# A change to a kernel

A Trainium2 kernel in raw Bass for eight cores. Each change is traced through the code before it is run; then its result is given, and at the end why.

## The inputs

From the reference program:

~~~python
kernel_name = 'mk_flamingo_gated_d1_seqx_r4_6cda47'
~~~

The reference program's inputs, by name, type and shape, before any split over the cores:

~~~text
x: float32 [16, 256, 512]
ctx_2048: float32 [16, 256, 512]
g_xattn: float32 [1]
g_ffn: float32 [1]
L0_xattn_time_decay: float32 [512]
L0_xattn_time_first: float32 [512]
L0_ffn_gate_w: float32 [8, 512]
L0_ffn_wd: float32 [8, 128, 512]
L0_ffn_bd: float32 [8, 128]
L0_ffn_wu: float32 [8, 512, 128]
L0_ffn_bu: float32 [8, 512]
L0_ffn_ws_d: float32 [128, 512]
L0_ffn_bs_d: float32 [128]
L0_ffn_ws_u: float32 [512, 128]
L0_ffn_bs_u: float32 [512]
~~~

## The kernel

This version passes the check below. Parts that the changes do not touch are left out, as marked.

~~~python
import numpy as np
import concourse.bass as bass
from concourse import mybir
from contextlib import ExitStack
B, T, C = 16, 256, 512
NE, BOT = 8, 128
P = 128
CORES = 8
ROWS = B * T // CORES
NT = ROWS // P
TILES_PER_SEQ = T // P
NC = C // P
NH = NE + 1
NG, PER_G = 3, 3
GROUP_H = PER_G * BOT
GROUP = [NE + GROUP_H, GROUP_H, GROUP_H]
GROUP_AT = [0, NC * GROUP[0], NC * (GROUP[0] + GROUP[1])]
WD_COLS = NC * sum(GROUP)
SLOT = P + 1
KB = 64
SPLIT_UP = 3
EPS = 1e-5
O_ID = 0
O_TD = O_ID + P
O_TF = O_TD + NC
O_GX = O_TF + NC
O_IOTA = O_GX + 2
N_SMALL = O_IOTA + NE
def build(nc, x, ctx, smalls, bias_up, bias_down, w_down, w_up, out):
    F32, F32R, U32 = mybir.dt.float32, mybir.dt.float32r, mybir.dt.uint32
    ACT = mybir.ActivationFunctionType
    ALU = mybir.AluOpType
    EXP_TANH, LN_EXP, GELU_TANH = "exp_and_others", "natural_log_exp_and_others", "gelu_and_others"
# ... lines 34 to 37 left out
    with stack:
        def sb(name, shape, dt=F32):
            return stack.enter_context(nc.sbuf_tensor(name, shape, dt))
        def ps(name, shape):
            return stack.enter_context(nc.psum_tensor(name, shape, F32))
        def sem(name):
            return stack.enter_context(nc.semaphore(name))
# ... lines 45 to 50 left out
        bu_raw = sb("bu_raw", [KB, C])
        bu = sb("bu", [P, C], F32R)
        bd_raw = sb("bd_raw", [NH, BOT])
        bd_hi, bd_lo = sb("bd_hi", [NH, BOT], F32R), sb("bd_lo", [NH, BOT], F32R)
        bd = sb("bd", [P, sum(GROUP)], F32R)
        pm = sb("pm", [P, P], F32R)
        sm = sb("sm", [P, N_SMALL])
# ... lines 58 to 66 left out
        act_h = sb("act_h", [P, NG, PER_G, BOT])
# ... lines 68 to 71 left out
        rate, decay = sb("rate", [P, NC]), sb("decay", [P, NC])
        s_old, s_new = sb("s_old", [P, NC]), sb("s_new", [P, NC])
        th2, tg = sb("th2", [P, 2]), sb("tg", [P, 2])
        mhalf = sb("mhalf", [P, 1])
        bn1, mv1 = sb("bn1", [P, NT, 6]), sb("mv1", [P, NT, 2])
        ve1, rs1, nm1 = sb("ve1", [P, NT]), sb("rs1", [P, NT]), sb("nm1", [P, NT])
        bn2, mv2 = sb("bn2", [P, NT, 6]), sb("mv2", [P, NT, 2])
        ve2, rs2 = sb("ve2", [P, NT]), sb("rs2", [P, NT])
        lg, top = sb("lg", [P, NT, NE]), sb("top", [P, NT, 8])
        topi = sb("topi", [P, NT, 8], U32)
        gap, th = sb("gap", [P, NT]), sb("th", [P, NT])
        first, both = sb("first", [P, NT, NE]), sb("both", [P, NT, 2, NE])
        share = sb("share", [P, NT, NH])
# ... lines 85 to 94 left out
        def wd_pair(w, g, half):
            at, n = GROUP_AT[g] + 2 * half * GROUP[g], 2 * GROUP[g]
            return w[:, at:at + n]
# ... lines 98 to 100 left out
        HALVES, WHOLE = [(0, 2), (2, NC)], [(0, NC)]
        PARTS = [HALVES] + [WHOLE] * (NT - 1)
        CUTS = [HALVES] * NT
        def count_to(of, t, part=-1):
            before = sum(len(q) for q in of[:t])
            return before + (len(of[t]) if part < 0 else part + 1)
        def parts_to(t, part=-1):
            return count_to(PARTS, t, part)
        def cuts_to(t, part=-1):
            return count_to(CUTS, t, part)
        def low_to(t, g):
            return NG * (t - SPLIT_UP) + g + 1
        small_in, bu_in, bd_in = sem("small_in"), sem("bu_in"), sem("bd_in")
# ... lines 114 to 122 left out
        bu_zero, bu_hi_done, bu_done = sem("bu_zero"), sem("bu_hi_done"), sem("bu_done")
        bd_zero, bd_hi_done, bd_lo_done, bd_done = sem("bd_zero"), sem("bd_hi_done"), sem("bd_lo_done"), sem("bd_done")
        pm_done, comb_zero, parts_zero = sem("pm_done"), sem("comb_zero"), sem("parts_zero")
        u_split, tanh_done, tg_done = sem("u_split"), sem("tanh_done"), sem("tg_done")
        decay_step, scales_done, decay_row_done = sem("decay_step"), sem("scales_done"), sem("decay_row_done")
        row_zero = sem("row_zero")
        mhalf_done, share0_done = sem("mhalf_done"), sem("share0_done")
        bn1_done, mv1_done, ve1_done = sem("bn1_done"), sem("mv1_done"), sem("ve1_done")
        rs1_done, nm1_done = sem("rs1_done"), sem("nm1_done")
        p_done, pT_half = sem("p_done"), sem("pT_half")
        pv_done, pT_done = sem("pv_done"), sem("pT_done")
        sc_done, carry_done, scan_done, nd_done = sem("sc_done"), sem("carry_done"), sem("scan_done"), sem("nd_done")
        ln_done, r0_done, dr_done, r1_done = sem("ln_done"), sem("r0_done"), sem("dr_done"), sem("r1_done")
        y_done, yT_done, x1_done = sem("y_done"), sem("yT_done"), sem("x1_done")
        bn2_done, mv2_done, ve2_done = sem("bn2_done"), sem("mv2_done"), sem("ve2_done")
        rs2_done = sem("rs2_done")
        norm_done, normT_done = sem("norm_done"), sem("normT_done")
        n_hi_done, n_lo_done = sem("n_hi_done"), sem("n_lo_done")
        down_done, gate_step, th_done = sem("down_done"), sem("gate_step"), sem("th_done")
        parts_step, combT_sb = sem("parts_step"), sem("combT_sb")
        gelu_done, scale_done, hT_done = sem("gelu_done"), sem("scale_done"), sem("hT_done")
        h_out_done, h_lo_done = sem("h_out_done"), sem("h_lo_done")
        up_done, fin_done = sem("up_done"), sem("fin_done")
        GS = 8
        block = stack.enter_context(nc.Block())
        @block.sync
        def _(sp):
            def load_x(t):
                sp.dma_start(xs[:, t, :], x_d[t]).then_inc(x_in[t], 16)
            def load_ctx(t):
                sp.dma_start(cv[:, t, :], ctx_d[t]).then_inc(ctx_in[t], 16)
            def load_down(g):
                at = slice(GROUP_AT[g], GROUP_AT[g] + NC * GROUP[g])
                sp.dma_start(wd_raw[:, at], w_down[:, at]).then_inc(wd_in[g], 16)
            def load_up(g):
                at = slice(PER_G * g, PER_G * (g + 1))
                sp.dma_start(wu_raw[:, at, :].rearrange("p n c -> p (n c)"),
                             w_up[:, PER_G * g * C:PER_G * (g + 1) * C]).then_inc(wu_in[g], 16)
            load_x(0)
            sp.dma_start(sm[:, :], smalls).then_inc(small_in, 16)
            load_ctx(0)
            load_x(1)
            load_ctx(1)
            sp.dma_start(bd_raw[:, :], bias_down).then_inc(bd_in, 16)
            load_down(0)
            sp.dma_start(bu_raw[:, :], bias_up).then_inc(bu_in, 16)
            load_down(2)
            load_x(2)
            load_down(1)
            load_ctx(2)
            load_up(0)
            load_up(1)
            sp.wait_ge(down_done, NG)
            load_up(2)
            load_x(3)
            load_ctx(3)
            for t in range(NT):
                sp.wait_ge(fin_done, t + 1)
                sp.dma_start(out_d[t], xs[:, t, :]).then_inc(out_done[t], 16)
            for t in range(NT):
                sp.wait_ge(out_done[t], 16)
        @block.tensor
        def _(pe):
            def keep_warm(n):
                for _ in range(n):
                    nc.tensor.matmul(up_ps[:, 0:P], ident, ident, start=True, stop=True)
            def front_part(t, half, k):
                src = (cv, pk)[k]
                for c in (2 * half, 2 * half + 1):
                    last = nc.tensor.transpose(front_ps[:, c, k, :], src[:, t, c * P:(c + 1) * P], ident)
                return last
            def transpose_first():
                for half in range(2):
                    pe.wait_ge(p_done, half + 1)
                    front_part(0, half, 1)
                for half in range(2):
                    pe.wait_ge(pv_done, half + 1)
                    front_part(0, half, 0).then_inc(pT_done, 1)
            def transpose_front(t, half):
                pe.wait_ge(nd_done, NC * (t - 1) + 2 * half + 2)
                pe.wait_ge(pv_done, parts_to(t))
                front_part(t, half, 1)
                front_part(t, half, 0).then_inc(pT_done, 1)
            def transpose_y(t):
                if t >= 1:
                    pe.wait_ge(gelu_done, NG * (t - 1) + 2)
                for part, (a, b) in enumerate(CUTS[t]):
                    pe.wait_ge(y_done, cuts_to(t, part))
                    for c in range(a, b):
                        last = nc.tensor.transpose(down_ps[:, 1, c * P:(c + 1) * P], nd[:, t % 2, c, 0, 0:P], ident)
                last.then_inc(yT_done, 1)
            def transpose_normed(t):
                pe.wait_ge(norm_done, t + 1)
                if t >= 1:
                    pe.wait_ge(gelu_done, NG * (t - 1) + 3)
                for c in range(NC):
                    last = nc.tensor.transpose(down_ps[:, 2, c * P:(c + 1) * P], normed[:, c * P:(c + 1) * P], ident)
                last.then_inc(normT_done, 1)
# ... lines 221 to 238 left out
            def down_low(t, g):
# ... lines 240 to 251 left out
                if t == 0 and g == 0:
                    pe.wait_ge(bd_done, 32)
                    pe.wait_ge(pm_done, 2)
                add_bias(g)
            def transpose_h(t, g):
                j = NG * t + g
                pe.wait_ge(scale_done, j + 1)
                if j >= 2:
                    pe.wait_ge(h_out_done, j - 1)
                    if (j - 2) // NG >= SPLIT_UP:
                        pe.wait_ge(h_lo_done, low_to((j - 2) // NG, (j - 2) % NG))
                for i in range(PER_G):
                    last = nc.tensor.transpose(hT_ps[:, j % 2, i * P:(i + 1) * P], act_h[:, g, i, :], ident)
                last.then_inc(hT_done, 1)
            def transpose_shares(t):
                pe.wait_ge(parts_step, 2 * t + 2)
                pe.wait_ge(h_out_done, NG * t + 1)
                if t >= SPLIT_UP:
                    pe.wait_ge(h_lo_done, low_to(t, 0))
                nc.tensor.transpose(hT_ps[0:KB, t % 2, GROUP_H:GROUP_H + P],
                                    parts[:, t, :, :].rearrange("p k e -> p (k e)").bitcast(F32),
                                    ident)
# ... lines 274 to 290 left out
            def up(t, g):
# ... lines 292 to 307 left out
                for i in at:
                    last = nc.tensor.matmul(up_ps[:, :], h_hi[:, i, :], wu_lo[:, i, :], start=False,
                                            stop=(i == NH - 1))
                last.then_inc(up_done, 1)
            pe.wait_ge(small_in, 16)
            keep_warm(4)
            transpose_first()
            keep_warm(26)
            transpose_y(0)
# ... lines 317 to 319 left out
            down_high(0, 0)
            down_high(0, 1)
            down_low(0, 0)
            transpose_front(1, 0)
            transpose_front(1, 1)
            down_low(0, 1)
            down_high(0, 2)
            down_low(0, 2)
            transpose_h(0, 1)
            for i in range(PER_G):
                up_plain(0, i)
            transpose_shares(0)
            transpose_h(0, 2)
            up_plain(0, 3)
            up_plain(0, 4)
            transpose_y(1)
            for i in range(5, 8):
                up_plain(0, i)
            transpose_normed(1)
            up_plain(0, 8)
            for t in range(1, NT):
                for g in range(NG):
                    if g == 1 and t + 1 < NT:
                        transpose_front(t + 1, 0)
                        transpose_front(t + 1, 1)
                    down_high(t, g)
                    down_low(t, g)
                transpose_h(t, 1)
                if t < SPLIT_UP:
                    for i in range(PER_G):
                        up_plain(t, i)
                    transpose_shares(t)
                    transpose_h(t, 2)
                    up_plain(t, 3)
                    up_plain(t, 4)
                    transpose_y(t + 1)
                    for i in range(5, 8):
                        up_plain(t, i)
                    transpose_normed(t + 1)
                    up_plain(t, 8)
                else:
                    up(t, 0)
                    transpose_shares(t)
                    transpose_h(t, 2)
                    if t + 1 < NT:
                        transpose_y(t + 1)
                    up(t, 1)
                    if t + 1 < NT:
                        transpose_normed(t + 1)
                    up(t, 2)
        @block.scalar
        def _(act):
            def exp_k(t):
                act.wait_ge(nm1_done, t + 1)
                for a, b in PARTS[t]:
                    nc.scalar.activation(pk[:, t, a * P:b * P], xs[:, t, a * P:b * P], ACT.Exp,
                                         bias=nm1[:, t:t + 1], scale=rs1[:, t:t + 1]).then_inc(p_done, 1)
            def decay_rows(half):
                at = slice(2 * half, 2 * half + 2)
                nc.scalar.activation(decay_row[:, at, :, 1:SLOT],
                                     decay[:, at].unsqueeze(2).unsqueeze(3).to_broadcast([P, 2, 2, P]),
                                     ACT.Copy).then_inc(decay_row_done, 1)
            def scan_copy(t, half):
                if t >= 2:
                    act.wait_ge(y_done, cuts_to(t - 2))
                    act.wait_ge(carry_done, t)
                act.wait_ge(pT_done, 2 * t + half + 1)
                for c in (2 * half, 2 * half + 1):
                    nc.scalar.activation(nd[:, t % 2, c, :, 1:SLOT], front_ps[:, c, :, :],
                                         ACT.Copy, scale=s_old[:, c:c + 1]).then_inc(sc_done, 1)
            def reciprocals(t, part):
                a, b = CUTS[t][part]
                act.wait_ge(nd_done, NC * t + b)
                if t >= 2:
                    act.wait_ge(y_done, cuts_to(t - 2))
                nc.scalar.activation(recip[:, t % 2, a:b, :], nd[:, t % 2, a:b, 1, 0:P], ACT.Ln).then_inc(ln_done, 1)
                act.wait_ge(ln_done, cuts_to(t, part))
                nc.scalar.activation(recip[:, t % 2, a:b, :], recip[:, t % 2, a:b, :], ACT.Exp,
                                     scale=-1.0).then_inc(r0_done, 1)
            def norm_hi(t):
                act.wait_ge(normT_done, t + 1)
                if t >= 1:
                    act.wait_ge(down_done, NG * t)
                for a, b in PARTS[t]:
                    nc.scalar.activation(n_hi[:, a:b, :].rearrange("p c n -> p (c n)"),
                                         down_ps[:, 2, a * P:b * P], ACT.Copy).then_inc(n_hi_done, 1)
            def gelu(t, g):
                j = NG * t + g
                act.wait_ge(down_done, j + 1)
                if t >= 1:
                    act.wait_ge(hT_done, j - NG + 1)
                if g == 0:
                    act.wait_ge(gate_step, GS * t + 1)
                at = GROUP[g] - GROUP_H
                nc.scalar.activation(act_h[:, g, :, :].rearrange("p i b -> p (i b)"), down_ps[:, g, at:at + GROUP_H],
                                     ACT.Gelu).then_inc(gelu_done, 1)
            def gate_tanh(t):
                act.wait_ge(gate_step, GS * t + 3)
                nc.scalar.activation(th[:, t:t + 1], gap[:, t:t + 1], ACT.Tanh, scale=-0.5).then_inc(th_done, 1)
            def h_out(t, g):
                j = NG * t + g
                act.wait_ge(hT_done, j + 1)
                to = h_all if t < SPLIT_UP else h_hi
                if t not in (0, SPLIT_UP):
                    act.wait_ge(up_done, j - NG + 1)
                nc.scalar.activation(to[:, PER_G * g:PER_G * (g + 1), :].rearrange("p i n -> p (i n)"),
                                     hT_ps[:, j % 2, 0:GROUP_H], ACT.Copy).then_inc(h_out_done, 1)
            def shares_copy(t):
                act.wait_ge(hT_done, NG * t + NG)
                if t >= 1:
                    act.wait_ge(up_done, NG * t)
                else:
                    act.wait_ge(comb_zero, 1)
                nc.scalar.activation(combT[0:KB, :], hT_ps[0:KB, t % 2, GROUP_H:GROUP_H + P],
                                     ACT.Copy).then_inc(combT_sb, 1)
            def down_high(g, half):
                act.wait_ge(wd_in[g], 16)
                nc.scalar.activation(wd_pair(wd_hi, g, half), wd_pair(wd_raw, g, half),
                                     ACT.Copy).then_inc(wd_hi_done[g], 1)
            def down_negate(g, half):
                nc.scalar.activation(wd_pair(wd_lo, g, half), wd_pair(wd_raw, g, half),
                                     ACT.Copy, scale=-1.0).then_inc(wd_neg_done, 1)
            def place_bias(k, half, ready):
                act.wait_ge(ready, 1)
                nc.scalar.dma_start(bd[k:k + 1, NE:].rearrange("o (n b) -> o n b", b=BOT).bitcast(F32),
                                    half[:, :].bitcast(F32)).then_inc(bd_done, 16)
            def up_high(i):
                act.wait_ge(wu_in[i // PER_G], 16)
                nc.scalar.activation(wu_hi[:, i, :], wu_raw[:, i, :], ACT.Copy).then_inc(wu_hi_done, 1)
            def up_negate(i):
                act.wait_ge(wu_in[i // PER_G], 16)
                nc.scalar.activation(wu_lo[:, i, :], wu_raw[:, i, :], ACT.Copy, scale=-1.0).then_inc(wu_neg_done, 1)
            nc.scalar.preload_act_table_set(EXP_TANH)
            act.wait_ge(small_in, 16)
            nc.scalar.activation(th2[:, :], sm[:, O_GX:O_GX + 2], ACT.Tanh).then_inc(tanh_done, 1)
            nc.scalar.preload_act_table_set(LN_EXP)
            exp_k(0)
            nc.scalar.activation(rate[:, :], sm[:, O_TD:O_TD + NC], ACT.Exp).then_inc(decay_step, 1)
            act.wait_ge(u_split, 2)
            nc.scalar.activation(s_old[:, :], s_old[:, :], ACT.Exp, scale=-1.0).then_inc(scales_done, 1)
            act.wait_ge(decay_step, 1)
            nc.scalar.activation(decay[:, :], rate[:, :], ACT.Exp, scale=-1.0).then_inc(decay_step, 1)
            nc.scalar.activation(s_new[:, :], s_new[:, :], ACT.Exp).then_inc(scales_done, 1)
            act.wait_ge(decay_step, 2)
            decay_rows(0)
            act.wait_ge(scales_done, 1)
# ... lines 466 to 468 left out
            act.wait_ge(bd_in, 16)
            nc.scalar.activation(bd_hi[:, :], bd_raw[:, :], ACT.Copy).then_inc(bd_hi_done, 1)
            reciprocals(0, 0)
            down_high(0, 0)
            reciprocals(0, 1)
            down_high(0, 1)
            act.wait_ge(bd_zero, 1)
            place_bias(0, bd_hi, bd_hi_done)
            place_bias(1, bd_lo, bd_lo_done)
            act.wait_ge(bu_in, 16)
            act.wait_ge(bu_zero, 1)
            nc.scalar.activation(bu[0:KB, :], bu_raw[:, :], ACT.Copy).then_inc(bu_hi_done, 1)
            down_high(2, 0)
            down_negate(2, 0)
            down_high(2, 1)
# ... lines 484 to 486 left out
            down_high(1, 1)
            exp_k(1)
            nc.scalar.preload_act_table_set(GELU_TANH)
            scan_copy(1, 0)
            scan_copy(1, 1)
            gelu(0, 0)
            gate_tanh(0)
            gelu(0, 1)
            h_out(0, 0)
            gelu(0, 2)
            nc.scalar.preload_act_table_set(LN_EXP)
            h_out(0, 1)
            reciprocals(1, 0)
            reciprocals(1, 1)
            shares_copy(0)
            h_out(0, 2)
            exp_k(2)
            nc.scalar.preload_act_table_set(GELU_TANH)
            norm_hi(1)
            gelu(1, 0)
            gate_tanh(1)
            scan_copy(2, 0)
            scan_copy(2, 1)
            gelu(1, 1)
            h_out(1, 0)
            gelu(1, 2)
            nc.scalar.preload_act_table_set(LN_EXP)
            h_out(1, 1)
            reciprocals(2, 0)
            reciprocals(2, 1)
            up_high(0)
            shares_copy(1)
            h_out(1, 2)
            exp_k(3)
            nc.scalar.preload_act_table_set(GELU_TANH)
            up_negate(0)
            norm_hi(2)
            up_high(1)
            up_negate(1)
            up_high(2)
            gelu(2, 0)
            gate_tanh(2)
            scan_copy(3, 0)
            scan_copy(3, 1)
            up_negate(2)
            gelu(2, 1)
            h_out(2, 0)
            up_high(3)
            gelu(2, 2)
            nc.scalar.preload_act_table_set(LN_EXP)
            h_out(2, 1)
            reciprocals(3, 0)
            reciprocals(3, 1)
            up_negate(3)
            shares_copy(2)
            h_out(2, 2)
            nc.scalar.preload_act_table_set(GELU_TANH)
            up_high(4)
            up_negate(4)
            up_high(5)
            up_negate(5)
            for i in range(6, NH):
                up_high(i)
            norm_hi(3)
            for i in range(6, NH):
                up_negate(i)
            gelu(3, 0)
# ... lines 554 to 561 left out
        def _(dve):
            V = nc.vector
            def measure1(t):
                dve.wait_ge(x_in[t], 16)
                V.bn_stats(bn1[:, t, :], xs[:, t, :]).then_inc(bn1_done, 1)
            def merge1(t):
                dve.wait_ge(bn1_done, t + 1)
                V.bn_aggr(mv1[:, t, :], bn1[:, t, :]).then_inc(mv1_done, 1)
                dve.wait_ge(mv1_done, t + 1)
                V.tensor_scalar(ve1[:, t:t + 1], mv1[:, t, 1:2], EPS, None, ALU.add).then_inc(ve1_done, 1)
            def shift1(t):
                dve.wait_ge(rs1_done, t + 1)
                V.scalar_tensor_tensor(nm1[:, t:t + 1], mv1[:, t, 0:1], -1.0, rs1[:, t:t + 1], ALU.mult,
                                       ALU.mult).then_inc(nm1_done, 1)
            def weigh_ctx(t):
                dve.wait_ge(ctx_in[t], 16)
                for part, (a, b) in enumerate(PARTS[t]):
                    at = slice(a * P, b * P)
                    dve.wait_ge(p_done, parts_to(t, part))
                    V.tensor_tensor(cv[:, t, at], cv[:, t, at], pk[:, t, at], ALU.mult).then_inc(pv_done, 1)
            def carry(t):
                before = nd[:, t % 2, :, :, 0:1]
                if t >= 2:
                    dve.wait_ge(y_done, cuts_to(t - 2))
                if t % TILES_PER_SEQ == 0:
                    V.memset(before, 0.0).then_inc(carry_done, 1)
                else:
                    dve.wait_ge(scan_done, 2 * t)
                    V.tensor_copy(before, nd[:, (t - 1) % 2, :, :, P:SLOT]).then_inc(carry_done, 1)
            def scan(t, half):
                at = slice(2 * half, 2 * half + 2)
                dve.wait_ge(sc_done, NC * t + 2 * half + 2)
                dve.wait_ge(carry_done, t + 1)
                if t == 0:
                    dve.wait_ge(row_zero, 1)
                    dve.wait_ge(decay_row_done, half + 1)
                row = nd[:, t % 2, at, :, :].rearrange("p c k s -> p (c k s)")
                V.tensor_tensor_scan(row, decay_row[:, at, :, :].rearrange("p c k s -> p (c k s)"), row, 0.0,
                                     ALU.mult, ALU.add).then_inc(scan_done, 1)
            def present(t, half):
                dve.wait_ge(scan_done, 2 * t + half + 1)
                if t == 0:
                    dve.wait_ge(scales_done, 2)
                for c in (2 * half, 2 * half + 1):
                    V.scalar_tensor_tensor(nd[:, t % 2, c, :, 0:P], front_ps[:, c, :, :],
                                           s_new[:, c:c + 1], nd[:, t % 2, c, :, 0:P], ALU.mult,
                                           ALU.add).then_inc(nd_done, 1)
            def quotient(t, part):
                a, b = CUTS[t][part]
                r = recip[:, t % 2, a:b, :]
                num, den = nd[:, t % 2, a:b, 0, 0:P], nd[:, t % 2, a:b, 1, 0:P]
                dve.wait_ge(r0_done, cuts_to(t, part))
                V.tensor_tensor(den, den, r, ALU.mult).then_inc(dr_done, 1)
                dve.wait_ge(dr_done, cuts_to(t, part))
                V.scalar_tensor_tensor(r, den, 2.0, r, ALU.subtract, ALU.mult).then_inc(r1_done, 1)
                dve.wait_ge(r1_done, cuts_to(t, part))
                V.tensor_tensor(num, num, r, ALU.mult).then_inc(y_done, 1)
            def residual(t):
                dve.wait_ge(yT_done, t + 1)
                if t == 0:
                    dve.wait_ge(tg_done, 2)
                V.scalar_tensor_tensor(xs[:, t, :], down_ps[:, 1, :], tg[:, 0:1], xs[:, t, :], ALU.mult,
                                       ALU.add).then_inc(x1_done, 1)
            def stats2(t):
                dve.wait_ge(x1_done, t + 1)
                V.bn_stats(bn2[:, t, :], xs[:, t, :]).then_inc(bn2_done, 1)
                dve.wait_ge(bn2_done, t + 1)
                V.bn_aggr(mv2[:, t, :], bn2[:, t, :]).then_inc(mv2_done, 1)
                dve.wait_ge(mv2_done, t + 1)
                V.tensor_scalar(ve2[:, t:t + 1], mv2[:, t, 1:2], EPS, None, ALU.add).then_inc(ve2_done, 1)
            def norm(t):
                dve.wait_ge(rs2_done, t + 1)
                if t >= 1:
                    dve.wait_ge(normT_done, t)
                V.tensor_scalar(normed[:, :], xs[:, t, :], mv2[:, t, 0:1], rs2[:, t:t + 1], ALU.subtract,
                                ALU.mult).then_inc(norm_done, 1)
            def norm_lo(t):
                dve.wait_ge(n_hi_done, parts_to(t))
                if t >= 1:
                    dve.wait_ge(down_done, NG * t)
                V.tensor_tensor(n_lo[:, :, :].rearrange("p c n -> p (c n)"), down_ps[:, 2, :],
                                n_hi[:, :, :].rearrange("p c n -> p (c n)").bitcast(F32),
                                ALU.subtract).then_inc(n_lo_done, 1)
# ... lines 645 to 660 left out
            def shares(t):
                dve.wait_ge(th_done, t + 1)
                dve.wait_ge(gate_step, GS * t + 7)
                V.scalar_tensor_tensor(share[:, t, 1:NH], both[:, t, 1, :], th[:, t:t + 1], both[:, t, 0, :], ALU.mult,
                                       ALU.add).then_inc(gate_step, 1)
            def down_low(g, c):
                dve.wait_ge(wd_hi_done[g], c // 2 + 1)
                V.tensor_tensor(wd_at(wd_lo, g, c), wd_at(wd_raw, g, c), wd_at(wd_hi, g, c).bitcast(F32),
                                ALU.subtract).then_inc(wd_lo_done, 1)
# ... lines 670 to 686 left out
            def finish(t):
                dve.wait_ge(up_done, NG * t + NG)
                V.scalar_tensor_tensor(xs[:, t, :], up_ps[:, :], tg[:, 1:2], xs[:, t, :], ALU.mult,
                                       ALU.add).then_inc(fin_done, 1)
            V.memset(bd[:, :].bitcast(F32), 0.0).then_inc(bd_zero, 1)
            V.memset(combT[:, :].bitcast(F32), 0.0).then_inc(comb_zero, 1)
            V.memset(bu[:, :].bitcast(F32), 0.0).then_inc(bu_zero, 1)
            carry(0)
            measure1(0)
            merge1(0)
            dve.wait_ge(small_in, 16)
            V.tensor_scalar(s_old[:, :], sm[:, O_TF:O_TF + NC], 0.0, None, ALU.max).then_inc(u_split, 1)
            V.tensor_scalar(s_new[:, :], sm[:, O_TF:O_TF + NC], 0.0, None, ALU.min).then_inc(u_split, 1)
            shift1(0)
            dve.wait_ge(tanh_done, 1)
            for k, f in enumerate((-1.0, 0.5)):
                V.tensor_scalar(tg[:, k:k + 1], th2[:, k:k + 1], f, None, ALU.mult).then_inc(tg_done, 1)
            weigh_ctx(0)
            scan(0, 0)
            present(0, 0)
            scan(0, 1)
            present(0, 1)
            quotient(0, 0)
            quotient(0, 1)
            measure1(1)
            residual(0)
            stats2(0)
            merge1(1)
            norm(0)
            shift1(1)
            down_low(0, 0)
            down_low(0, 1)
            norm_lo(0)
            down_low(0, 2)
            down_low(0, 3)
            weigh_ctx(1)
            for c in range(NC):
                down_low(1, c)
            routing(0)
            shares(0)
            scale(0, 0)
            carry(1)
            scan(1, 0)
            present(1, 0)
            scale(0, 1)
            scan(1, 1)
            present(1, 1)
            scale(0, 2)
            quotient(1, 0)
            quotient(1, 1)
            measure1(2)
            residual(1)
            stats2(1)
            merge1(2)
            norm(1)
            shift1(2)
            norm_lo(1)
            weigh_ctx(2)
            finish(0)
            routing(1)
            shares(1)
            scale(1, 0)
            carry(2)
            scan(2, 0)
            present(2, 0)
            scale(1, 1)
            scan(2, 1)
            present(2, 1)
            scale(1, 2)
            measure1(3)
            quotient(2, 0)
            merge1(3)
            quotient(2, 1)
            shift1(3)
            residual(2)
            stats2(2)
            norm(2)
            weigh_ctx(3)
            norm_lo(2)
            finish(1)
            routing(2)
            shares(2)
            scale(2, 0)
            carry(3)
            scan(3, 0)
            present(3, 0)
            scale(2, 1)
            scan(3, 1)
            present(3, 1)
            scale(2, 2)
            quotient(3, 0)
# ... lines 778 to 793 left out
        def _(pool):
            Q = nc.gpsimd
            def rstd1(t):
                pool.wait_ge(ve1_done, t + 1)
                Q.tensor_tensor(rs1[:, t:t + 1], ve1[:, t:t + 1], mhalf[:, :], ALU.pow).then_inc(rs1_done, 1)
            def rstd2(t):
                pool.wait_ge(ve2_done, t + 1)
                Q.tensor_tensor(rs2[:, t:t + 1], ve2[:, t:t + 1], mhalf[:, :], ALU.pow).then_inc(rs2_done, 1)
            def share_parts(t):
                pool.wait_ge(gate_step, GS * t + GS)
                high = parts[:, t, :, 0:NH]
                Q.tensor_copy(high, share[:, t, :].unsqueeze(1).to_broadcast([P, 2, NH])).then_inc(parts_step, 1)
                pool.wait_ge(parts_step, 2 * t + 1)
                Q.tensor_tensor(parts[:, t, 0, NH:2 * NH], share[:, t, :], parts[:, t, 0, 0:NH].bitcast(F32),
                                ALU.subtract).then_inc(parts_step, 1)
            def up_residue(g):
                at = slice(PER_G * g, PER_G * (g + 1))
                raw, lo = (w[:, at, :].rearrange("p n c -> p (n c)") for w in (wu_raw, wu_lo))
                pool.wait_ge(wu_hi_done, PER_G * (g + 1))
                pool.wait_ge(wu_neg_done, PER_G * (g + 1))
                Q.dma_start(lo, raw, accum_op=ALU.add).then_inc(wu_lo_done[g], 16)
            Q.memset(mhalf[:, :], -0.5).then_inc(mhalf_done, 1)
            Q.memset(decay_row[:, :, :, 0:1], 0.0).then_inc(row_zero, 1)
            Q.memset(pm[:, :].bitcast(F32), 0.0).then_inc(pm_done, 1)
            Q.memset(parts[:, :, :, :].bitcast(F32), 0.0).then_inc(parts_zero, 1)
            Q.memset(share[:, :, 0], 2.0).then_inc(share0_done, 1)
            pool.wait_ge(pm_done, 1)
            Q.memset(pm[0:2, :].bitcast(F32), 1.0).then_inc(pm_done, 1)
            pool.wait_ge(mhalf_done, 1)
            rstd1(0)
            pool.wait_ge(bd_hi_done, 1)
            Q.tensor_tensor(bd_lo[:, :], bd_raw[:, :], bd_hi[:, :].bitcast(F32), ALU.subtract).then_inc(bd_lo_done, 1)
            pool.wait_ge(bu_hi_done, 1)
            pool.wait_ge(y_done, cuts_to(0))
            Q.tensor_tensor(bu[KB // 2:KB, :], bu_raw[KB // 2:KB, :], bu[KB // 2:KB, :].bitcast(F32),
                            ALU.subtract).then_inc(bu_done, 1)
            pool.wait_ge(bu_done, 1)
            rstd2(0)
            rstd1(1)
            pool.wait_ge(wd_neg_done, 2)
            at = slice(GROUP_AT[NG - 1], GROUP_AT[NG - 1] + NC * GROUP[NG - 1])
            Q.dma_start(wd_lo[:, at], wd_raw[:, at], accum_op=ALU.add).then_inc(wd_sum_done, 16)
            pool.wait_ge(parts_zero, 1)
            pool.wait_ge(share0_done, 1)
            share_parts(0)
            rstd2(1)
            rstd1(2)
            share_parts(1)
            rstd1(3)
            rstd2(2)
            share_parts(2)
            up_residue(0)
            rstd2(3)
            up_residue(1)
            up_residue(2)
            share_parts(3)
def kernel(x, ctx_2048, g_xattn, g_ffn, L0_xattn_time_decay, L0_xattn_time_first, L0_ffn_gate_w, L0_ffn_wd,
# ... lines 851 to 853 left out
    def a(v):
        return np.asarray(v)
# ... lines 856 to 861 left out
    smalls = np.zeros((P, N_SMALL), np.float32)
# ... lines 863 to 877 left out
    aps = [nc.dram_tensor(name, v.shape, mybir.dt.from_np(v.dtype), kind="ExternalInput").ap()
           for name, v in per_core[0].items()]
    out = nc.dram_tensor("out", (ROWS, C), mybir.dt.float32, kind="ExternalOutput").ap()
# ... lines 881 to 884 left out
~~~

## The check

Each version is built for the chip and then run in the instruction-level simulator with its race detector on. The run must end, and the outputs must be finite and agree with the reference within bounds. A version can fail by a data race, a semaphore race, a deadlock, NaN or inf, wrong values, a read of memory that it has not written, or a refusal by the build. The simulator fills memory that was never written with NaN and refuses most reads of bytes that still belong to an earlier tile. The race detector takes semaphore waits and drains, with what follows from them, as order. Queue order serves between TensorE's matmuls and transposes, except in the row-tile case below; on another engine it does not order a compute instruction's write after an earlier compute instruction's read, whatever the distance. It also counts as data races, when nothing orders them, two engines on one PSUM bank and 32-partition quadrant, reads included; two matmuls from different row tiles of one tiling mode into one bank and quadrant; and two Pool instructions in which different Q7 cores both read or both write the same 16 partitions, the cores being counted from each operand's start partition. A wait on an engine's compute instruction covers its earlier compute instructions. Most reads of SBUF or PSUM bytes last written under another tensor's name are refused, padding included.

## Change 1, to the kernel above

~~~diff
--- before.py
+++ after.py
@@ -19,6 +19,7 @@
 SLOT = P + 1
 KB = 64
 SPLIT_UP = 3
+Y_AFTER, NORM_AFTER = [6, 5, 5], [9, 8, 8]
 EPS = 1e-5
 O_ID = 0
 O_TD = O_ID + P
@@ -72,11 +73,10 @@
         rate, decay = sb("rate", [P, NC]), sb("decay", [P, NC])
         s_old, s_new = sb("s_old", [P, NC]), sb("s_new", [P, NC])
         th2, tg = sb("th2", [P, 2]), sb("tg", [P, 2])
-        mhalf = sb("mhalf", [P, 1])
         bn1, mv1 = sb("bn1", [P, NT, 6]), sb("mv1", [P, NT, 2])
-        ve1, rs1, nm1 = sb("ve1", [P, NT]), sb("rs1", [P, NT]), sb("nm1", [P, NT])
+        rs1, nm1 = sb("rs1", [P, NT]), sb("nm1", [P, NT])
         bn2, mv2 = sb("bn2", [P, NT, 6]), sb("mv2", [P, NT, 2])
-        ve2, rs2 = sb("ve2", [P, NT]), sb("rs2", [P, NT])
+        rs2 = sb("rs2", [P, NT])
         lg, top = sb("lg", [P, NT, NE]), sb("top", [P, NT, 8])
         topi = sb("topi", [P, NT, 8], U32)
         gap, th = sb("gap", [P, NT]), sb("th", [P, NT])
@@ -126,15 +126,15 @@
         u_split, tanh_done, tg_done = sem("u_split"), sem("tanh_done"), sem("tg_done")
         decay_step, scales_done, decay_row_done = sem("decay_step"), sem("scales_done"), sem("decay_row_done")
         row_zero = sem("row_zero")
-        mhalf_done, share0_done = sem("mhalf_done"), sem("share0_done")
-        bn1_done, mv1_done, ve1_done = sem("bn1_done"), sem("mv1_done"), sem("ve1_done")
+        share0_done = sem("share0_done")
+        bn1_done, mv1_done = sem("bn1_done"), sem("mv1_done")
         rs1_done, nm1_done = sem("rs1_done"), sem("nm1_done")
         p_done, pT_half = sem("p_done"), sem("pT_half")
         pv_done, pT_done = sem("pv_done"), sem("pT_done")
         sc_done, carry_done, scan_done, nd_done = sem("sc_done"), sem("carry_done"), sem("scan_done"), sem("nd_done")
         ln_done, r0_done, dr_done, r1_done = sem("ln_done"), sem("r0_done"), sem("dr_done"), sem("r1_done")
         y_done, yT_done, x1_done = sem("y_done"), sem("yT_done"), sem("x1_done")
-        bn2_done, mv2_done, ve2_done = sem("bn2_done"), sem("mv2_done"), sem("ve2_done")
+        bn2_done, mv2_done = sem("bn2_done"), sem("mv2_done")
         rs2_done = sem("rs2_done")
         norm_done, normT_done = sem("norm_done"), sem("normT_done")
         n_hi_done, n_lo_done = sem("n_hi_done"), sem("n_lo_done")
@@ -159,16 +159,15 @@
                 sp.dma_start(wu_raw[:, at, :].rearrange("p n c -> p (n c)"),
                              w_up[:, PER_G * g * C:PER_G * (g + 1) * C]).then_inc(wu_in[g], 16)
             load_x(0)
-            sp.dma_start(sm[:, :], smalls).then_inc(small_in, 16)
             load_ctx(0)
             load_x(1)
             load_ctx(1)
             sp.dma_start(bd_raw[:, :], bias_down).then_inc(bd_in, 16)
             load_down(0)
+            load_x(2)
+            load_down(2)
+            load_down(1)
             sp.dma_start(bu_raw[:, :], bias_up).then_inc(bu_in, 16)
-            load_down(2)
-            load_x(2)
-            load_down(1)
             load_ctx(2)
             load_up(0)
             load_up(1)
@@ -195,14 +194,14 @@
                 for half in range(2):
                     pe.wait_ge(p_done, half + 1)
                     front_part(0, half, 1)
-                for half in range(2):
                     pe.wait_ge(pv_done, half + 1)
                     front_part(0, half, 0).then_inc(pT_done, 1)
-            def transpose_front(t, half):
-                pe.wait_ge(nd_done, NC * (t - 1) + 2 * half + 2)
+            def transpose_front(t):
                 pe.wait_ge(pv_done, parts_to(t))
-                front_part(t, half, 1)
-                front_part(t, half, 0).then_inc(pT_done, 1)
+                for half in range(2):
+                    pe.wait_ge(nd_done, NC * (t - 1) + 2 * half + 2)
+                    front_part(t, half, 1)
+                    front_part(t, half, 0).then_inc(pT_done, 1)
             def transpose_y(t):
                 if t >= 1:
                     pe.wait_ge(gelu_done, NG * (t - 1) + 2)
@@ -310,7 +309,7 @@
                                             stop=(i == NH - 1))
                 last.then_inc(up_done, 1)
             pe.wait_ge(small_in, 16)
-            keep_warm(4)
+            keep_warm(8)
             transpose_first()
             keep_warm(26)
             transpose_y(0)
@@ -320,52 +319,38 @@
             down_high(0, 0)
             down_high(0, 1)
             down_low(0, 0)
-            transpose_front(1, 0)
-            transpose_front(1, 1)
+            transpose_front(1)
             down_low(0, 1)
             down_high(0, 2)
             down_low(0, 2)
             transpose_h(0, 1)
-            for i in range(PER_G):
-                up_plain(0, i)
-            transpose_shares(0)
-            transpose_h(0, 2)
-            up_plain(0, 3)
-            up_plain(0, 4)
-            transpose_y(1)
-            for i in range(5, 8):
-                up_plain(0, i)
-            transpose_normed(1)
-            up_plain(0, 8)
-            for t in range(1, NT):
-                for g in range(NG):
-                    if g == 1 and t + 1 < NT:
-                        transpose_front(t + 1, 0)
-                        transpose_front(t + 1, 1)
-                    down_high(t, g)
-                    down_low(t, g)
-                transpose_h(t, 1)
+            for t in range(NT):
+                if t >= 1:
+                    for g in range(NG):
+                        down_high(t, g)
+                        down_low(t, g)
+                    transpose_h(t, 1)
                 if t < SPLIT_UP:
                     for i in range(PER_G):
                         up_plain(t, i)
                     transpose_shares(t)
                     transpose_h(t, 2)
-                    up_plain(t, 3)
-                    up_plain(t, 4)
+                    for i in range(3, Y_AFTER[t]):
+                        up_plain(t, i)
                     transpose_y(t + 1)
-                    for i in range(5, 8):
+                    up_plain(t, Y_AFTER[t])
+                    if t + 2 < NT:
+                        transpose_front(t + 2)
+                    for i in range(Y_AFTER[t] + 1, NORM_AFTER[t]):
                         up_plain(t, i)
                     transpose_normed(t + 1)
-                    up_plain(t, 8)
+                    for i in range(NORM_AFTER[t], NH):
+                        up_plain(t, i)
                 else:
                     up(t, 0)
                     transpose_shares(t)
                     transpose_h(t, 2)
-                    if t + 1 < NT:
-                        transpose_y(t + 1)
                     up(t, 1)
-                    if t + 1 < NT:
-                        transpose_normed(t + 1)
                     up(t, 2)
         @block.scalar
         def _(act):
@@ -439,26 +424,32 @@
             def down_negate(g, half):
                 nc.scalar.activation(wd_pair(wd_lo, g, half), wd_pair(wd_raw, g, half),
                                      ACT.Copy, scale=-1.0).then_inc(wd_neg_done, 1)
-            def place_bias(k, half, ready):
-                act.wait_ge(ready, 1)
-                nc.scalar.dma_start(bd[k:k + 1, NE:].rearrange("o (n b) -> o n b", b=BOT).bitcast(F32),
-                                    half[:, :].bitcast(F32)).then_inc(bd_done, 16)
+            def scale_h(t, g):
+                j = NG * t + g
+                act.wait_ge(gelu_done, j + 1)
+                act.wait_ge(gate_step, GS * t + GS)
+                for i in range(PER_G):
+                    e = PER_G * g + i
+                    last = nc.scalar.activation(act_h[:, g, i, :], act_h[:, g, i, :], ACT.Copy,
+                                                scale=share[:, t, e:e + 1])
+                last.then_inc(scale_done, 1)
             def up_high(i):
                 act.wait_ge(wu_in[i // PER_G], 16)
                 nc.scalar.activation(wu_hi[:, i, :], wu_raw[:, i, :], ACT.Copy).then_inc(wu_hi_done, 1)
             def up_negate(i):
                 act.wait_ge(wu_in[i // PER_G], 16)
                 nc.scalar.activation(wu_lo[:, i, :], wu_raw[:, i, :], ACT.Copy, scale=-1.0).then_inc(wu_neg_done, 1)
+            nc.scalar.dma_start(sm[:, :], smalls).then_inc(small_in, 16)
             nc.scalar.preload_act_table_set(EXP_TANH)
             act.wait_ge(small_in, 16)
             nc.scalar.activation(th2[:, :], sm[:, O_GX:O_GX + 2], ACT.Tanh).then_inc(tanh_done, 1)
             nc.scalar.preload_act_table_set(LN_EXP)
+            nc.scalar.activation(rate[:, :], sm[:, O_TD:O_TD + NC], ACT.Exp).then_inc(decay_step, 1)
+            act.wait_ge(decay_step, 1)
+            nc.scalar.activation(decay[:, :], rate[:, :], ACT.Exp, scale=-1.0).then_inc(decay_step, 1)
             exp_k(0)
-            nc.scalar.activation(rate[:, :], sm[:, O_TD:O_TD + NC], ACT.Exp).then_inc(decay_step, 1)
             act.wait_ge(u_split, 2)
             nc.scalar.activation(s_old[:, :], s_old[:, :], ACT.Exp, scale=-1.0).then_inc(scales_done, 1)
-            act.wait_ge(decay_step, 1)
-            nc.scalar.activation(decay[:, :], rate[:, :], ACT.Exp, scale=-1.0).then_inc(decay_step, 1)
             nc.scalar.activation(s_new[:, :], s_new[:, :], ACT.Exp).then_inc(scales_done, 1)
             act.wait_ge(decay_step, 2)
             decay_rows(0)
@@ -472,12 +463,6 @@
             down_high(0, 0)
             reciprocals(0, 1)
             down_high(0, 1)
-            act.wait_ge(bd_zero, 1)
-            place_bias(0, bd_hi, bd_hi_done)
-            place_bias(1, bd_lo, bd_lo_done)
-            act.wait_ge(bu_in, 16)
-            act.wait_ge(bu_zero, 1)
-            nc.scalar.activation(bu[0:KB, :], bu_raw[:, :], ACT.Copy).then_inc(bu_hi_done, 1)
             down_high(2, 0)
             down_negate(2, 0)
             down_high(2, 1)
@@ -487,67 +472,71 @@
             down_high(1, 1)
             exp_k(1)
             nc.scalar.preload_act_table_set(GELU_TANH)
+            act.wait_ge(bu_in, 16)
+            act.wait_ge(bu_zero, 1)
+            nc.scalar.activation(bu[0:KB, :], bu_raw[:, :], ACT.Copy).then_inc(bu_hi_done, 1)
             scan_copy(1, 0)
             scan_copy(1, 1)
             gelu(0, 0)
             gate_tanh(0)
             gelu(0, 1)
+            scale_h(0, 1)
             h_out(0, 0)
             gelu(0, 2)
             nc.scalar.preload_act_table_set(LN_EXP)
             h_out(0, 1)
             reciprocals(1, 0)
             reciprocals(1, 1)
+            exp_k(2)
+            nc.scalar.preload_act_table_set(GELU_TANH)
             shares_copy(0)
             h_out(0, 2)
-            exp_k(2)
-            nc.scalar.preload_act_table_set(GELU_TANH)
+            scan_copy(2, 0)
+            scan_copy(2, 1)
             norm_hi(1)
             gelu(1, 0)
             gate_tanh(1)
-            scan_copy(2, 0)
-            scan_copy(2, 1)
             gelu(1, 1)
+            up_high(0)
             h_out(1, 0)
             gelu(1, 2)
             nc.scalar.preload_act_table_set(LN_EXP)
             h_out(1, 1)
             reciprocals(2, 0)
             reciprocals(2, 1)
-            up_high(0)
+            exp_k(3)
+            nc.scalar.preload_act_table_set(GELU_TANH)
             shares_copy(1)
             h_out(1, 2)
-            exp_k(3)
-            nc.scalar.preload_act_table_set(GELU_TANH)
             up_negate(0)
+            scan_copy(3, 0)
+            scan_copy(3, 1)
             norm_hi(2)
             up_high(1)
             up_negate(1)
             up_high(2)
             gelu(2, 0)
             gate_tanh(2)
-            scan_copy(3, 0)
-            scan_copy(3, 1)
             up_negate(2)
             gelu(2, 1)
+            up_high(3)
             h_out(2, 0)
-            up_high(3)
             gelu(2, 2)
             nc.scalar.preload_act_table_set(LN_EXP)
             h_out(2, 1)
             reciprocals(3, 0)
             reciprocals(3, 1)
+            nc.scalar.preload_act_table_set(GELU_TANH)
             up_negate(3)
             shares_copy(2)
             h_out(2, 2)
-            nc.scalar.preload_act_table_set(GELU_TANH)
             up_high(4)
             up_negate(4)
             up_high(5)
             up_negate(5)
+            norm_hi(3)
             for i in range(6, NH):
                 up_high(i)
-            norm_hi(3)
             for i in range(6, NH):
                 up_negate(i)
             gelu(3, 0)
@@ -567,8 +556,6 @@
             def merge1(t):
                 dve.wait_ge(bn1_done, t + 1)
                 V.bn_aggr(mv1[:, t, :], bn1[:, t, :]).then_inc(mv1_done, 1)
-                dve.wait_ge(mv1_done, t + 1)
-                V.tensor_scalar(ve1[:, t:t + 1], mv1[:, t, 1:2], EPS, None, ALU.add).then_inc(ve1_done, 1)
             def shift1(t):
                 dve.wait_ge(rs1_done, t + 1)
                 V.scalar_tensor_tensor(nm1[:, t:t + 1], mv1[:, t, 0:1], -1.0, rs1[:, t:t + 1], ALU.mult,
@@ -627,8 +614,6 @@
                 V.bn_stats(bn2[:, t, :], xs[:, t, :]).then_inc(bn2_done, 1)
                 dve.wait_ge(bn2_done, t + 1)
                 V.bn_aggr(mv2[:, t, :], bn2[:, t, :]).then_inc(mv2_done, 1)
-                dve.wait_ge(mv2_done, t + 1)
-                V.tensor_scalar(ve2[:, t:t + 1], mv2[:, t, 1:2], EPS, None, ALU.add).then_inc(ve2_done, 1)
             def norm(t):
                 dve.wait_ge(rs2_done, t + 1)
                 if t >= 1:
@@ -698,28 +683,30 @@
             V.tensor_scalar(s_old[:, :], sm[:, O_TF:O_TF + NC], 0.0, None, ALU.max).then_inc(u_split, 1)
             V.tensor_scalar(s_new[:, :], sm[:, O_TF:O_TF + NC], 0.0, None, ALU.min).then_inc(u_split, 1)
             shift1(0)
-            dve.wait_ge(tanh_done, 1)
-            for k, f in enumerate((-1.0, 0.5)):
-                V.tensor_scalar(tg[:, k:k + 1], th2[:, k:k + 1], f, None, ALU.mult).then_inc(tg_done, 1)
             weigh_ctx(0)
+            measure1(1)
             scan(0, 0)
             present(0, 0)
             scan(0, 1)
             present(0, 1)
+            dve.wait_ge(tanh_done, 1)
+            for k, f in enumerate((-1.0, 0.5)):
+                V.tensor_scalar(tg[:, k:k + 1], th2[:, k:k + 1], f, None, ALU.mult).then_inc(tg_done, 1)
             quotient(0, 0)
             quotient(0, 1)
-            measure1(1)
+            measure1(2)
             residual(0)
             stats2(0)
             merge1(1)
+            merge1(2)
             norm(0)
             shift1(1)
             down_low(0, 0)
             down_low(0, 1)
             norm_lo(0)
+            weigh_ctx(1)
             down_low(0, 2)
             down_low(0, 3)
-            weigh_ctx(1)
             for c in range(NC):
                 down_low(1, c)
             routing(0)
@@ -728,50 +715,47 @@
             carry(1)
             scan(1, 0)
             present(1, 0)
-            scale(0, 1)
+            shift1(2)
             scan(1, 1)
             present(1, 1)
             scale(0, 2)
             quotient(1, 0)
             quotient(1, 1)
-            measure1(2)
+            weigh_ctx(2)
             residual(1)
             stats2(1)
-            merge1(2)
             norm(1)
-            shift1(2)
+            carry(2)
+            scan(2, 0)
             norm_lo(1)
-            weigh_ctx(2)
-            finish(0)
+            present(2, 0)
+            measure1(3)
+            merge1(3)
             routing(1)
             shares(1)
             scale(1, 0)
-            carry(2)
-            scan(2, 0)
-            present(2, 0)
+            finish(0)
+            scan(2, 1)
             scale(1, 1)
-            scan(2, 1)
             present(2, 1)
+            shift1(3)
             scale(1, 2)
-            measure1(3)
             quotient(2, 0)
-            merge1(3)
             quotient(2, 1)
-            shift1(3)
+            weigh_ctx(3)
             residual(2)
             stats2(2)
             norm(2)
-            weigh_ctx(3)
+            carry(3)
+            scan(3, 0)
             norm_lo(2)
-            finish(1)
+            present(3, 0)
             routing(2)
             shares(2)
             scale(2, 0)
-            carry(3)
-            scan(3, 0)
-            present(3, 0)
+            finish(1)
+            scan(3, 1)
             scale(2, 1)
-            scan(3, 1)
             present(3, 1)
             scale(2, 2)
             quotient(3, 0)
@@ -794,11 +778,15 @@
         def _(pool):
             Q = nc.gpsimd
             def rstd1(t):
-                pool.wait_ge(ve1_done, t + 1)
-                Q.tensor_tensor(rs1[:, t:t + 1], ve1[:, t:t + 1], mhalf[:, :], ALU.pow).then_inc(rs1_done, 1)
+                pool.wait_ge(mv1_done, t + 1)
+                Q.tensor_scalar(rs1[:, t:t + 1], mv1[:, t, 1:2], EPS, -0.5, ALU.add, ALU.pow).then_inc(rs1_done, 1)
             def rstd2(t):
-                pool.wait_ge(ve2_done, t + 1)
-                Q.tensor_tensor(rs2[:, t:t + 1], ve2[:, t:t + 1], mhalf[:, :], ALU.pow).then_inc(rs2_done, 1)
+                pool.wait_ge(mv2_done, t + 1)
+                Q.tensor_scalar(rs2[:, t:t + 1], mv2[:, t, 1:2], EPS, -0.5, ALU.add, ALU.pow).then_inc(rs2_done, 1)
+            def place_bias(k, half, ready):
+                pool.wait_ge(ready, 1)
+                Q.dma_start(bd[k:k + 1, NE:].rearrange("o (n b) -> o n b", b=BOT).bitcast(F32),
+                            half[:, :].bitcast(F32)).then_inc(bd_done, 16)
             def share_parts(t):
                 pool.wait_ge(gate_step, GS * t + GS)
                 high = parts[:, t, :, 0:NH]
@@ -812,34 +800,34 @@
                 pool.wait_ge(wu_hi_done, PER_G * (g + 1))
                 pool.wait_ge(wu_neg_done, PER_G * (g + 1))
                 Q.dma_start(lo, raw, accum_op=ALU.add).then_inc(wu_lo_done[g], 16)
-            Q.memset(mhalf[:, :], -0.5).then_inc(mhalf_done, 1)
             Q.memset(decay_row[:, :, :, 0:1], 0.0).then_inc(row_zero, 1)
             Q.memset(pm[:, :].bitcast(F32), 0.0).then_inc(pm_done, 1)
             Q.memset(parts[:, :, :, :].bitcast(F32), 0.0).then_inc(parts_zero, 1)
             Q.memset(share[:, :, 0], 2.0).then_inc(share0_done, 1)
             pool.wait_ge(pm_done, 1)
             Q.memset(pm[0:2, :].bitcast(F32), 1.0).then_inc(pm_done, 1)
-            pool.wait_ge(mhalf_done, 1)
             rstd1(0)
             pool.wait_ge(bd_hi_done, 1)
             Q.tensor_tensor(bd_lo[:, :], bd_raw[:, :], bd_hi[:, :].bitcast(F32), ALU.subtract).then_inc(bd_lo_done, 1)
-            pool.wait_ge(bu_hi_done, 1)
-            pool.wait_ge(y_done, cuts_to(0))
-            Q.tensor_tensor(bu[KB // 2:KB, :], bu_raw[KB // 2:KB, :], bu[KB // 2:KB, :].bitcast(F32),
-                            ALU.subtract).then_inc(bu_done, 1)
-            pool.wait_ge(bu_done, 1)
+            pool.wait_ge(bd_zero, 1)
+            place_bias(0, bd_hi, bd_hi_done)
+            place_bias(1, bd_lo, bd_lo_done)
             rstd2(0)
             rstd1(1)
+            rstd1(2)
             pool.wait_ge(wd_neg_done, 2)
             at = slice(GROUP_AT[NG - 1], GROUP_AT[NG - 1] + NC * GROUP[NG - 1])
             Q.dma_start(wd_lo[:, at], wd_raw[:, at], accum_op=ALU.add).then_inc(wd_sum_done, 16)
             pool.wait_ge(parts_zero, 1)
             pool.wait_ge(share0_done, 1)
             share_parts(0)
+            pool.wait_ge(bu_hi_done, 1)
+            pool.wait_ge(nd_done, NC + NC)
+            Q.tensor_tensor(bu[KB // 2:KB, :], bu_raw[KB // 2:KB, :], bu[KB // 2:KB, :].bitcast(F32),
+                            ALU.subtract).then_inc(bu_done, 1)
             rstd2(1)
-            rstd1(2)
+            rstd1(3)
             share_parts(1)
-            rstd1(3)
             rstd2(2)
             share_parts(2)
             up_residue(0)
~~~

### Trace

1. The hunks in the diff's order.
   - `Y_AFTER`, `NORM_AFTER` index lists for PE.
   - `mhalf`, `ve1`, `ve2` and their semaphores go.
   - SP: `smalls` leaves; `bu_raw` and the `load_down` calls are reordered.
   - PE: `transpose_first` interleaves k by half; `transpose_front(t)` does both halves of `front_ps`; the main loop places `transpose_front(t + 2)` among the up matmuls.
   - ACT: `place_bias` leaves, `scale_h` arrives (`act_h`, `share`, `scale_done`); `smalls` is loaded here; `exp_k`, `scan_copy`, `bu` and table loads move.
   - DVE: `scale(0, 1)` goes; `measure1`, `merge1`, `shift1`, `weigh_ctx`, `carry`, `scan`, `finish` move.
   - Pool: `rstd1`/`rstd2` become one `tensor_scalar`; `place_bias` arrives; the `bu` residue moves behind `share_parts(0)` and loses a wait on `bu_done`.

2. Does a reader of `sm` overtake its load? ACT, PE and DVE all have `wait_ge(small_in, 16)`, and one DMA posts the 16. No printed reader starts earlier.

3. Do the removed `ve` buffers leave a gap? `rstd1(t)` waits `mv1_done >= t+1` and reads `mv1[:, t, 1:2]`, written by `bn_aggr` with that increment. `shift1` reads `mv1` after `rs1_done >= t+1`, which follows Pool's wait on `mv1_done`. `rs2` and `norm` run the same chain. Operands are SBUF, fp32, legal for Pool. Closed.

4. Can `front_ps` collide? One c holds 2×128 fp32 = 1 KiB, so a half is 2 KiB, one bank if the tensor begins on a bank. `transpose_front(2)` waits `nd_done >= 6` for half 0 and 8 for half 1. The readers `scan_copy` and `present` of half 0 are then done: `present(1,0)` makes counts 5 and 6 and itself follows the copies. `transpose_first` posts `pT_done` after both k of a half, so ACT reads half 0 while PE writes half 1. Closed.

5. Do the moved waits deadlock? Tile 2: `weigh_ctx(2)` needs `exp_k(2)`, which needs `shift1(2)`, now before `scan(1, 1)`; `rstd1(2)` needs `mv1_done >= 3`, given by the early `merge1(2)`. On PE `transpose_front(2)` follows `up_plain(0, 6)`, which needs `h_out(0, 2)`, printed before `scan_copy(2, 0)`. `scan(2,0)` then precedes `norm_lo(1)`; `norm_hi(1)` follows `scan_copy(2, 1)` and `transpose_normed(1)`, for which `norm(1)` is already issued. `rstd1(3)` waits `mv1_done >= 4`, and `merge1(3)` comes after `norm(1)`, fed by the earlier `rstd2(1)`. `finish(0)` now follows `scale(1, 0)`; `up(0)` needs nothing after it. The last tile runs `transpose_y(3)` after `up_plain(2, 4)` and `transpose_normed(3)` before i = 8. No cycle in the printed lines.

6. Is `bd` still placed properly? Pool waits `bd_zero`, `bd_hi_done`, then `bd_lo_done`; two DMAs give 32, and PE waits 32. Only the full total is used.

7. What does `scale_h(0, 1)` read? It waits `gelu_done >= 2` and `gate_step >= 8`. It reads share columns 3 to 5, written by `shares(0)` with increment eight, and not column 0 from Pool. `act_h[:, 1]` is written by `gelu(0, 1)`, count 2. Data is ready.

8. Who now increments `scale_done`? Formerly DVE alone gave 1, 2, 3 in queue order. Now `scale(0, 0)` is on DVE, `last.then_inc(scale_done, 1)` is on ACT, and `scale(0, 2)` is on DVE. Is the ACT increment ordered after `scale(0, 0)`? ACT's condition `gate_step >= 8` comes from `shares(0)`, which DVE issues just before `scale(0, 0)`. `gelu(0, 1)` waits `down_done >= 2` only at t = 0. Nothing printed makes ACT wait for `scale(0, 0)`. The two increments are concurrent.

9. Which wait can tell them apart? `transpose_h(t, g)` waits `scale_done >= j + 1`. For j = 0 this is 1, which either increment meets: if ACT's arrived first, PE would transpose `act_h[:, 0]` while DVE still scales it. The call `transpose_h(0, 0)` is in left-out lines, but `h_out(0, 0)` waits `hT_done >= 1` and reads slot 0, and `shares_copy(0)` needs three, so it exists. An order could be supplied only if that call came before the increment of `down_done` to 2; its position is not printed. For j = 1 the wait is 2; `scale(0, 2)` is behind `gelu(0, 2)`, queued after `scale_h`, if the left-out `scale` waits on it, so 2 there means both first increments.

10. Does the moved `bu` residue have safe neighbours? It acts on partitions 32 to 63, so counted from the start partition core 0 takes 32 to 47. The preceding Pool instruction is the `tensor_tensor` of `share_parts(0)`, over 128 partitions, where core 2 takes 32 to 47. The Trainium skill states that consecutive Pool instructions are no barrier between the cores. Is there a wait covering it? `bu_hi_done` is ACT's; `nd_done >= 8` is `present(1, 1)`, whose chain covers `rstd1(2)` through `shift1(2)`, but `rstd1(2)` precedes `share_parts(0)`. Nothing waits for `parts_step >= 2` on this path. Both instructions read these partitions from different cores without order: a second fault under the check's rule. Behind it, `wait_ge(bu_done, 1)` is gone as well; whether `mv2_done >= 2` covers the residue depends on left-out PE waits.

11. Weighing. Two faults stand. The `scale_done` one arises as `scale_h(0, 1)` completes, soon after `shares(0)`; the Pool one needs `present(1, 1)`, behind two scans, hence later. The first hinges on the unseen place of `transpose_h(0, 0)`, the second is wholly printed apart from that timing. The forecast is a semaphore race on `scale_done`, with the Pool data race as the close alternative.

Verdict before the run: it fails with a semaphore race (chance of passing: 12 in 100).

### Result

The version was refused by the build.

~~~text
AssertionError: tensor_scalar on nc.gpsimd: op0=add and op1=pow must each be one of bypass, add, subtract, mult, max, min, is_equal, is_gt, is_ge, is_le, is_lt, the Pool engine's TENSOR_SCALAR op set (neuron-cc: NCC_IXCG966 "Instruction engine check failed (Pool)"; a bit-vector op pair is a Vector-engine-only form there, NCC_IBIR766). not_equal and the bit-vector ops run on nc.vector.tensor_scalar; divide, pow, mod and abs_max on neither engine's tensor_scalar
  line 869, in kernel: build(nc, *aps, out)
  line 777, in build: @block.gpsimd
  line 809, in _: rstd1(0)
  line 782, in rstd1: Q.tensor_scalar(rs1[:, t:t + 1], mv1[:, t, 1:2], EPS, -0.5, ALU.add, ALU.pow).then_inc(rs1_done, 1)
~~~

## Trying a fix

The build refuses `tensor_scalar` on `nc.gpsimd` with op0=add, op1=pow: its Pool op set has no pow. `rstd1(0)` reaches it first; `rstd2` has the same form. The change set it off by folding the `ve1`/`ve2` additions and the `mhalf` power into one Pool instruction. A repair needs a legal power; this one gets it without returning the addition to DVE. The unchanged kernel builds the `tensor_tensor` pow with `mhalf`; add alone is in Pool's set. So Pool adds EPS, waits for that result, then raises it. Step 8's race is mended by making `scale_h` wait for the earlier `scale_done` count. For step 10's, the `bu` residue waits for `parts_step` 2, and `rstd2(1)` for `bu_done`, since cores 0 and 1 process partitions 32 to 63 there.

~~~diff
--- before.py
+++ after.py
@@ -75,4 +75,6 @@
         th2, tg = sb("th2", [P, 2]), sb("tg", [P, 2])
         bn1, mv1 = sb("bn1", [P, NT, 6]), sb("mv1", [P, NT, 2])
+        mhalf = sb("mhalf", [P, 1])
+        ve1, ve2 = sb("ve1", [P, NT]), sb("ve2", [P, NT])
         rs1, nm1 = sb("rs1", [P, NT]), sb("nm1", [P, NT])
         bn2, mv2 = sb("bn2", [P, NT, 6]), sb("mv2", [P, NT, 2])
@@ -127,5 +129,6 @@
         decay_step, scales_done, decay_row_done = sem("decay_step"), sem("scales_done"), sem("decay_row_done")
         row_zero = sem("row_zero")
-        share0_done = sem("share0_done")
+        mhalf_done, share0_done = sem("mhalf_done"), sem("share0_done")
+        ve1_done, ve2_done = sem("ve1_done"), sem("ve2_done")
         bn1_done, mv1_done = sem("bn1_done"), sem("mv1_done")
         rs1_done, nm1_done = sem("rs1_done"), sem("nm1_done")
@@ -429,4 +432,5 @@
                 act.wait_ge(gelu_done, j + 1)
                 act.wait_ge(gate_step, GS * t + GS)
+                act.wait_ge(scale_done, j)
                 for i in range(PER_G):
                     e = PER_G * g + i
@@ -780,8 +784,12 @@
             def rstd1(t):
                 pool.wait_ge(mv1_done, t + 1)
-                Q.tensor_scalar(rs1[:, t:t + 1], mv1[:, t, 1:2], EPS, -0.5, ALU.add, ALU.pow).then_inc(rs1_done, 1)
+                Q.tensor_scalar(ve1[:, t:t + 1], mv1[:, t, 1:2], EPS, None, ALU.add).then_inc(ve1_done, 1)
+                pool.wait_ge(ve1_done, t + 1)
+                Q.tensor_tensor(rs1[:, t:t + 1], ve1[:, t:t + 1], mhalf[:, :], ALU.pow).then_inc(rs1_done, 1)
             def rstd2(t):
                 pool.wait_ge(mv2_done, t + 1)
-                Q.tensor_scalar(rs2[:, t:t + 1], mv2[:, t, 1:2], EPS, -0.5, ALU.add, ALU.pow).then_inc(rs2_done, 1)
+                Q.tensor_scalar(ve2[:, t:t + 1], mv2[:, t, 1:2], EPS, None, ALU.add).then_inc(ve2_done, 1)
+                pool.wait_ge(ve2_done, t + 1)
+                Q.tensor_tensor(rs2[:, t:t + 1], ve2[:, t:t + 1], mhalf[:, :], ALU.pow).then_inc(rs2_done, 1)
             def place_bias(k, half, ready):
                 pool.wait_ge(ready, 1)
@@ -801,4 +809,5 @@
                 pool.wait_ge(wu_neg_done, PER_G * (g + 1))
                 Q.dma_start(lo, raw, accum_op=ALU.add).then_inc(wu_lo_done[g], 16)
+            Q.memset(mhalf[:, :], -0.5).then_inc(mhalf_done, 1)
             Q.memset(decay_row[:, :, :, 0:1], 0.0).then_inc(row_zero, 1)
             Q.memset(pm[:, :].bitcast(F32), 0.0).then_inc(pm_done, 1)
@@ -807,4 +816,5 @@
             pool.wait_ge(pm_done, 1)
             Q.memset(pm[0:2, :].bitcast(F32), 1.0).then_inc(pm_done, 1)
+            pool.wait_ge(mhalf_done, 1)
             rstd1(0)
             pool.wait_ge(bd_hi_done, 1)
@@ -823,7 +833,9 @@
             share_parts(0)
             pool.wait_ge(bu_hi_done, 1)
+            pool.wait_ge(parts_step, 2)
             pool.wait_ge(nd_done, NC + NC)
             Q.tensor_tensor(bu[KB // 2:KB, :], bu_raw[KB // 2:KB, :], bu[KB // 2:KB, :].bitcast(F32),
                             ALU.subtract).then_inc(bu_done, 1)
+            pool.wait_ge(bu_done, 1)
             rstd2(1)
             rstd1(3)
~~~

Pool now uses add alone and the earlier pow form, each result waited for. The new ACT wait needs only `scale(0, 0)`, whose printed inputs precede it, and makes the `scale_done` increments an order. The residue's waits look back on Pool's own queue, so they add no cycle. Buffers and semaphores return to earlier totals. The main risk is another race or deadlock in moved work whose waits are left out, never reached because the build stopped first. Chance of passing: 77 in 100.

The patched version passed the check.

The run confirms that the split form builds and passes; the patched version was not run on a chip. The patch cures the refusal. DVE stays free of the addition, but Pool's one-instruction form is given up, and `scale_h(0, 1)` can no longer overlap `scale(0, 0)`. The wait on `scale_done` rests partly on the left-out `scale` and the unseen `transpose_h(0, 0)`. No run tested it, or the two waits around the residue, alone.

## Why change 1 failed

The rule that decides the case is a build rule, and it comes from the message: the set of ALU ops that an engine accepts belongs to the instruction form. Before the change the two ops never shared a form on Pool: DVE made the addition and Pool raised the result in a `tensor_tensor`. `rstd2` carried the same pair as `rstd1`, behind the point where the build stopped.

On a chip. The build refuses this version, so no program exists and nothing reaches a chip.

The trace in hindsight. Step 3 went wrong. It closed both new instructions with "Operands are SBUF, fp32, legal for Pool", checking memory, dtype and waits but not the ops. The hunk itself showed the risk: `ALU.pow` moved from `tensor_tensor` to `tensor_scalar`, a form that no printed line of the passing kernel uses with `pow`. The printed code raises the question; the message states the op set that answers it.

Steps 8 and 9 name a likely second fault: ACT's increment of `scale_done` and PE's wait on it are printed, while DVE's `scale` and the call `transpose_h(0, 0)` are in left-out lines. In step 10 the unordered pair, the `tensor_tensor` of `share_parts(0)` against the `bu` residue with its shifted cores, stands on printed lines. Neither was shown by a run: the build stopped first, and the patched version already has waits for both. Step 11 ranked only faults of execution and left a build refusal out.

To carry over. When a change fuses two instructions into one `tensor_scalar` on Pool, check each ALU op against the op set of that instruction on that engine, because `pow` accepted in `tensor_tensor` is refused in `tensor_scalar`.
